# A change to a kernel

A Trainium2 kernel in raw Bass. Each change is traced through the code before it is run; then its result is given, and at the end why.

## The inputs

From the reference program:

~~~python
kernel_name = 'mk_gnn_resnorm_d1_gnn_r8_0c3a28'
_drawn_inputs = setup_inputs
def setup_inputs(seed: int=0):
    np.random.seed(seed)
    _w = jnp.asarray
    def _rec_inputs():
        import jax
        import jax.numpy as jnp
        _gk = jax.random.key(seed)
        x = -0.000202 + 1 * jax.random.normal(jax.random.fold_in(_gk, 1), (12500, 128), jnp.float32)
        src = jax.random.randint(jax.random.fold_in(_gk, 2), (200000,), 0, 12500, jnp.int32)
        dst = jnp.minimum((12500 * jax.random.uniform(jax.random.fold_in(_gk, 3), (200000,)) ** 2.0).astype(jnp.int32), 99999)
        _o = jnp.argsort(dst, stable=True)
        src = src[_o]
        dst = dst[_o]
        edge_attr_128 = 7.68618e-05 + 1.00005 * jax.random.normal(jax.random.fold_in(_gk, 11), (200000, 128), jnp.float32)
        return (x, src, dst, edge_attr_128)
    x, src, dst, edge_attr_128 = _rec_inputs()
    def _L0_gnn_setup():
        import jax, jax.numpy as jnp
        import numpy as np
        HIDDEN = 128
        HEADS = 8
        HEAD_DIM = HIDDEN // HEADS
        N_NODES = 6250
        N_EDGES = 62500
        key = jax.random.key(seed)
        ks = jax.random.split(key, 12)
        s = 1.0 / np.sqrt(HIDDEN)
        inp = {'edge_state': jax.random.normal(ks[0], (N_NODES, HIDDEN), jnp.float32), 'lg_edge_index': jax.random.randint(ks[1], (2, N_EDGES), 0, N_NODES, jnp.int64), 'angle_emb': jax.random.normal(ks[2], (N_EDGES, HIDDEN), jnp.float32), 'Wq': jax.random.normal(ks[3], (HIDDEN, HIDDEN), jnp.float32) * s, 'bq': jnp.zeros((HIDDEN,), jnp.float32), 'Wk': jax.random.normal(ks[4], (HIDDEN, HIDDEN), jnp.float32) * s, 'bk': jnp.zeros((HIDDEN,), jnp.float32), 'Wv': jax.random.normal(ks[5], (HIDDEN, HIDDEN), jnp.float32) * s, 'bv': jnp.zeros((HIDDEN,), jnp.float32), 'We': jax.random.normal(ks[6], (HIDDEN, HIDDEN), jnp.float32) * s, 'Wskip': jax.random.normal(ks[7], (HIDDEN, HIDDEN), jnp.float32) * s, 'bskip': jnp.zeros((HIDDEN,), jnp.float32), 'Wbeta': jax.random.normal(ks[8], (3 * HIDDEN, 1), jnp.float32) * s, 'ln_gamma': jnp.ones((HIDDEN,), jnp.float32), 'ln_beta': jnp.zeros((HIDDEN,), jnp.float32)}
        return inp
    _L0_gnn_all = _L0_gnn_setup()
    _L0_gnn_in = {k: v for k, v in _L0_gnn_all.items() if k in ('Wq', 'bq', 'Wk', 'bk', 'Wv', 'bv', 'We', 'Wskip', 'bskip', 'Wbeta', 'ln_gamma', 'ln_beta')}
    del _L0_gnn_all
    return {'x': x, 'src': src, 'dst': dst, 'edge_attr_128': edge_attr_128, 'L0_gnn_Wq': _L0_gnn_in['Wq'], 'L0_gnn_bq': _L0_gnn_in['bq'], 'L0_gnn_Wk': _L0_gnn_in['Wk'], 'L0_gnn_bk': _L0_gnn_in['bk'], 'L0_gnn_Wv': _L0_gnn_in['Wv'], 'L0_gnn_bv': _L0_gnn_in['bv'], 'L0_gnn_We': _L0_gnn_in['We'], 'L0_gnn_Wskip': _L0_gnn_in['Wskip'], 'L0_gnn_bskip': _L0_gnn_in['bskip'], 'L0_gnn_Wbeta': _L0_gnn_in['Wbeta'], 'L0_gnn_ln_gamma': _L0_gnn_in['ln_gamma'], 'L0_gnn_ln_beta': _L0_gnn_in['ln_beta']}
def setup_inputs(seed=0):
    import zlib
    import numpy as np
    out = dict(_drawn_inputs(seed))
    spreads = {'L0_gnn_bq': (0.0, 0.386),
     'L0_gnn_bk': (0.0, 0.8),
     'L0_gnn_bv': (0.0, 0.1),
     'L0_gnn_bskip': (0.0, 0.1),
     'L0_gnn_ln_gamma': (1.0, 0.2),
     'L0_gnn_ln_beta': (0.0, 0.1)}
    factors = {}
    for name, (base, spread) in spreads.items():
        noise = np.random.default_rng([zlib.crc32(name.encode()), seed]).standard_normal(out[name].shape)
        drawn = base * np.exp(spread * noise) if base else spread * noise
        out[name] = jnp.asarray(drawn.astype(out[name].dtype))
    for name, factor in factors.items():
        out[name] = (out[name] * factor).astype(out[name].dtype)
    return out
~~~

## The kernel

This version passes the check below. Parts that the changes do not touch are left out, as marked.

~~~python
import math
from contextlib import ExitStack
import concourse.bass as bass
from concourse import mybir
F32 = mybir.dt.float32
BF16 = mybir.dt.bfloat16
I32 = mybir.dt.int32
ALU = mybir.AluOpType
ACT = mybir.ActivationFunctionType
AX_X = mybir.AxisListType.X
RMAX = bass.bass_isa.ReduceOp.max
P = 128
H = 8
D = 16
C = H * D
N_NODES = 12500
N_EDGES = 200000
TILES_G = 4
EDGES_G = TILES_G * P
TILES_Q = 2 * TILES_G
PAIRS = 2 * -(-N_EDGES // (4 * EDGES_G))
GROUPS = 2 * PAIRS
TILES = GROUPS * TILES_G
EDGES = TILES * P
BLOCKS = 99
ROWS = BLOCKS * P
OUT_BLOCKS = 98
AC = C + H
PAIR = TILES_Q * P
FP = PAIRS // 2
FK = GROUPS // FP
LAG = 4
KEPT = 112
EPS = 1e-5
RANGE = 60.0
BIG = 1e30
TB = 3
TSLOTS = 3
ROUND = 4
KVQ_DMAS = 6
W_DMAS = 6
ZERO_DMAS = 11
ZERO_W = BLOCKS * AC // ZERO_DMAS
UNITS = OUT_BLOCKS // 2
ALL_UNITS = UNITS + 2
UW = 2 * P
CG = C + 1
STAGES = ("xr", "seen", "gate", "keep", "mix", "inv1", "off1", "unit", "turn", "bend", "back", "rows", "spread", "inv2",
          "off2", "norm", "out")
IN_LOOP = (0, 1, 1, 1, 2, 1, 1, 1, 1, 1, 2, 1, 2, 1, 1, 1, 2)
BEHIND = (0, 1, 1, 1, 1, 1, 1, 1, 1, 1, 1, 1, 1, 1, 1, 1, 2)
STEPS = PAIRS + 28
def plan():
    at, ready = {}, []
    p0 = 0
    for u in range(ALL_UNITS):
        if u < UNITS:
            done = PAIRS * math.sqrt(min(1.0, (u + 1) * UW / N_NODES))
            p0 = max(p0 + 1, math.ceil(done + 5.2))
            if p0 < PAIRS + 4:
                p0 += p0 % 2
            ready.append(min(GROUPS, 2 * p0 - 8))
        else:
            p0 += 1
        step = p0
        for stage, near, far in zip(STAGES, IN_LOOP, BEHIND):
            step += near if step + near <= PAIRS else far
            at.setdefault(stage, {}).setdefault(step, []).append(u)
    last = max(max(steps) for steps in at.values())
    assert last < STEPS and max(ready) == GROUPS
    return at, ready
def build(nc, xT, x, eaT, srcT, dstT, dst, edgeT, w, out):
    ctx = ExitStack()
    with ctx:
        def sb(name, shape, dt=F32):
            return ctx.enter_context(nc.sbuf_tensor(name, shape, dt))
        def ps(name, shape):
            return ctx.enter_context(nc.psum_tensor(name, shape, F32))
        def sem(name):
            return ctx.enter_context(nc.semaphore(name))
        kv_tab = nc.dram_tensor("kv_tab", (ROWS, 2 * C), F32).ap()
        q_tab = nc.dram_tensor("q_tab", (ROWS, C), F32).ap()
        sum_tab = nc.dram_tensor("sum_tab", (ROWS, AC), F32).ap()
        first_tab = nc.dram_tensor("first_tab", (GROUPS, AC), F32).ap()
        max_tab = nc.dram_tensor("max_tab", (ROWS, H), F32).ap()
        rel_row = nc.dram_tensor("rel_row", (1, EDGES), BF16).ap()
        e_ps = [ps(f"e_ps{u}", [P, 512]) for u in range(2)]
        q_ps = [ps(f"q_ps{u}", [P, 512]) for u in range(2)]
        sum_ps = [ps(f"sum_ps{u}", [P, 512]) for u in range(2)]
        max_ps = ps("max_ps", [P, 512])
        neg_ps = max_ps[:, 256:257]
        wt_ps = ps("wt_ps", [P, 512])
        row_id = wt_ps[:, 256:257]
        wt = wt_ps[:, 0:2 * TILES_Q * H].rearrange("p (a t h) -> p a t h", a=4, t=TILES_G)
        w_kvq = sb("w_kvq", [P, 3 * C])
        b_kvq = sb("b_kvq", [P, 3 * C])
        we = sb("we", [P, C])
        wskip = sb("wskip", [P, CG])
        skip_row = sb("skip_row", [1, CG])
        skip_junk = sb("skip_junk", [P, C])
        bskip = sb("bskip", [P, C])
# ... lines 102 to 123 left out
        lows = sb("lows", [P, PAIRS])
        spread = sb("spread", [P, 4])
        wide = sb("wide", [P, 1], I32)
        kv = sb("kv", [P, 4, TILES_G, 2 * C])
# ... lines 128 to 186 left out
        def part(*shape):
            size = 1
            for n in shape:
                size *= n
            view = logit[:, carve[0]:carve[0] + size]
            carve[0] += size
            if len(shape) == 1:
                return view
            names = ["a", "b", "c"][:len(shape)]
            return view.rearrange(f"p ({' '.join(names)}) -> p {' '.join(names)}", **dict(zip(names, shape)))
        ring = part(ROUND, TILES_Q * H)
        u_sum = part(4, 2, AC)
# ... lines 199 to 201 left out
        u_bent = part(3, 2, P)
        u_row = part(4, 2, C)
        u_junk = part(2, C)
        u_rz = part(8, 2, H)
# ... lines 206 to 263 left out
        hotne_ok = sem("hotne_ok")
        disten_ok = sem("disten_ok")
        negm_ok = sem("negm_ok")
        exp_ok = sem("exp_ok")
        denom_ok = sem("denom_ok")
        rowid_ok = sem("rowid_ok")
        sums_ok = sem("sums_ok")
        kve_ok = sem("kve_ok")
        prod_ok = sem("prod_ok")
        logit_ok = sem("logit_ok")
        top_ok = sem("top_ok")
        negp_ok = sem("negp_ok")
        max_ok = sem("max_ok")
        hoten_ok = sem("hoten_ok")
        wv_ok = sem("wv_ok")
        rows_st = [sem(f"rows_st{p}") for p in range(2)]
        load_free = sem("load_free")
        edge_ld = sem("edge_ld")
        gap_ok = sem("gap_ok")
        again_ok = sem("again_ok")
        put_ok = sem("put_ok")
        mask_ok = sem("mask_ok")
        lower_ok = sem("lower_ok")
        end_ok = sem("end_ok")
        negs_ok = sem("negs_ok")
        scales_ok = sem("scales_ok")
        firsts_ld = sem("firsts_ld")
        firsts_ok = sem("firsts_ok")
        base_ld = sem("base_ld")
        fix_mm = sem("fix_mm")
        fix_ok = sem("fix_ok")
        fix_st = sem("fix_st")
        sums_st = sem("sums_st")
        rows_ld = [sem(f"rows_ld{p}") for p in range(2)]
        rows_out = [sem(f"rows_out{p}") for p in range(2)]
        spot_ld = sem("spot_ld")
        spot_mm = sem("spot_mm")
        spot_ev = sem("spot_ev")
        spot_out = sem("spot_out")
        xr_mm = sem("xr_mm")
        turn_mm = sem("turn_mm")
        back_mm = sem("back_mm")
        xr_ev = sem("xr_ev")
        gexp_ok = sem("gexp_ok")
        keep_ok = sem("keep_ok")
        unit_ok = sem("unit_ok")
        bend_ok = sem("bend_ok")
        row_ev = sem("row_ev")
        norm_ok = sem("norm_ok")
        den_ok = sem("den_ok")
        rz_ok = sem("rz_ok")
        att_ok = sem("att_ok")
        score_ok = sem("score_ok")
        gden_ok = sem("gden_ok")
        beta_ok = sem("beta_ok")
        gate_ready = sem("gate_ready")
        mix_ok = sem("mix_ok")
        bn_ok = [sem(f"bn_ok{k}") for k in range(2)]
        mv_ok = [sem(f"mv_ok{k}") for k in range(2)]
        inv_ok = [sem(f"inv_ok{k}") for k in range(2)]
        log_ok = [sem(f"log_ok{k}") for k in range(2)]
        eps_ok = sem("eps_ok")
        off_ok = [sem(f"off_ok{k}") for k in range(2)]
        ident2_ok = sem("ident2_ok")
        h_ld = sem("h_ld")
        h_st = sem("h_st")
        h_pe = sem("h_pe")
        h_act = sem("h_act")
        h_dve = sem("h_dve")
# ... lines 333 to 348 left out
        sum_rows = sum_tab.rearrange("(b p) c -> p b c", p=P)
        out_rows = out.rearrange("(b p) c -> p b c", p=P)
        dst_line = dst.rearrange("(one e) -> one e", one=1)
        later_rows = sum_tab[1:ROWS, :]
# ... lines 353 to 356 left out
        G_OWN, G_EXP, G_WV, G_DVE = 4, 18, 20, 23
        H_DVE, H_ACT, H_PE = 14, 10, 3
        at, ready = plan()
        SPOT_STEP = [t for t, us in at["xr"].items() if UNITS in us][0]
        def due(stage, t):
            return at[stage].get(t, [])
        def height(u):
            return P if u < UNITS else FP
        def unit_sums(u):
            return u_sum[:, u % 4, :, :] if u < UNITS else base[:, 2 * (u - UNITS):2 * (u - UNITS) + 2, :]
        xr_to = sum_ps[0][:, AC:AC + 2 * CG].rearrange("p (k c) -> p k c", k=2)
        turn_to = sum_ps[1][:, AC:AC + UW].rearrange("p (k c) -> p k c", k=2)
# ... lines 369 to 371 left out
        def back_to(u):
            return late_to if back_step[u] >= PAIRS + 2 else turn_to
        @block.sync
        def _(sp):
# ... lines 376 to 379 left out
            def table_load(i, j):
                sp.dma_start(xt_buf[:, j, :], xT[:, bass.ds((i * TSLOTS + j) * (TB * P), TB * P)]
                             ).then_inc(xt_ld[j], 16)
            def table_store(i, j):
                sp.wait_ge(tab_ev, (i * TSLOTS + j + 1) * TB)
                rows = bass.ds((i * TSLOTS + j) * TB, TB)
                sp.dma_start(kv_rows[:, rows, :], tab_buf[:, j, :, 0:2 * C]).then_inc(tab_st[j], 16)
                sp.dma_start(q_rows[:, rows, :], tab_buf[:, j, :, 2 * C:3 * C]).then_inc(tab_st[j], 16)
# ... lines 388 to 414 left out
            def window(g):
                return sp.value_load(dst_all[0:1, g * TILES_G:g * TILES_G + 1], min_val=0, max_val=N_NODES)
            def load_edges(q):
                if q >= 2:
                    sp.wait_ge(e_ok, 2 * q - 2)
                sp.dma_start(ea[:, q % 2, :], eaT[:, q * PAIR:(q + 1) * PAIR]).then_inc(ea_ld[q % 2], 16)
            def load_row(q):
                if q >= 2:
                    sp.wait_ge(hotne_ok, 2 * q - 2)
                sp.dma_start(row_b[:, q % 2, :], rel_row[:, q * PAIR:(q + 1) * PAIR].to_broadcast([P, PAIR])
                             ).then_inc(row_ld[q % 2], 16)
            def load_queries(q):
                nodes = [window(2 * q + u) for u in range(2)]
                if q >= 2:
                    sp.wait_ge(q_ok, 2 * q - 2)
                    sp.sem_inc(load_free, 1)
                for u in range(2):
                    sp.dma_start(q_win[:, 2 * (q % 2) + u, :], q_tab[bass.ds(nodes[u], P), :]
                                 ).then_inc(qw_ld[q % 2], 16)
            def store(g):
                w0 = window(g)
                if g:
                    sp.wait_ge(sums_st, 16 * g)
                else:
                    sp.wait_ge(zero_st, 32)
                sp.sem_inc(store_free, 1)
                sp.wait_ge(sums_ok, g + 1)
                sp.dma_start(later_rows[bass.ds(w0, KEPT), :], sums[1:1 + KEPT, g % 4, :]).then_inc(sums_st, 16)
            def store_first(q):
                par = q % 2
                sp.dma_start(first_tab[2 * q:2 * q + 2, :].rearrange("(one u) c -> one u c", one=1),
                             sums[0:1, 2 * par:2 * par + 2, :]).then_inc(rows_st[par], 16)
            def load_firsts():
                for p in range(2):
                    sp.wait_ge(rows_st[p], 16 * (PAIRS // 2))
                sp.dma_start(firsts[:, :, :], first_tab.rearrange("(p k) c -> p k c", k=FK)).then_inc(firsts_ld, 16)
            def load_unit(u):
                sp.wait_ge(sums_st, 16 * ready[u])
                if u >= 4:
                    sp.wait_ge(mix_ok, u - 3)
                if u >= 8:
                    sp.wait_ge(back_mm, u - 7)
                if u >= 2:
                    sp.wait_ge(att_ok, u - 1)
                    sp.wait_ge(xr_mm, u - 1)
                sp.dma_start(u_sum[:, u % 4, :, :], sum_rows[:, 2 * u:2 * u + 2, :]).then_inc(rows_ld[u % 2], 16)
                sp.dma_start(u_xt[:, u % 8, :, :], xT[:, u * UW:(u + 1) * UW].rearrange("p (k c) -> p k c", k=2)
                             ).then_inc(rows_ld[u % 2], 16)
            def store_unit(u):
                sp.wait_ge(norm_ok, u + 1)
                sp.dma_start(out_rows[:, 2 * u:2 * u + 2, :], u_row[:, u % 4, :, :]).then_inc(rows_out[u % 2], 16)
            with sp.If(grouped):
                for q in range(2):
                    load_edges(q)
                    load_row(q)
                    load_queries(q)
                sp.wait_ge(zeros_ok, 1)
                for row in (0, ROWS - P):
                    sp.dma_start(sum_tab[row:row + P, :], zeros[:, 0:AC]).then_inc(zero_st, 16)
                load_row(2)
                for q in range(2, STEPS):
                    if q < PAIRS:
                        load_edges(q)
                    if 4 <= q < PAIRS + 4:
                        store(2 * q - 8)
                    if q < PAIRS:
                        load_queries(q)
                    if q + 1 < PAIRS:
                        load_row(q + 1)
                    if 4 <= q < PAIRS + 4:
                        store(2 * q - 7)
                        store_first(q - 4)
                    if q == PAIRS + 4:
                        load_firsts()
                    for u in due("xr", q):
                        if u < UNITS:
                            load_unit(u)
                    for u in due("out", q):
                        if u < UNITS:
                            store_unit(u)
                for p in range(2):
                    sp.wait_ge(rows_out[p], 16 * ((UNITS + 1 - p) // 2))
                sp.wait_ge(spot_out, 16 * FK)
            sp.wait_ge(wide_ok, 1)
            general = sp.value_load(wide[0:1, 0:1], min_val=0, max_val=1)
            with sp.If(general):
                for k in range(ZERO_DMAS):
                    sp.dma_start(sum_zero[:, k * ZERO_W:(k + 1) * ZERO_W], zeros[:, :]).then_inc(g_init, 16)
                sp.wait_ge(g_low_ok, 1)
                sp.dma_start(max_tab.rearrange("(p j) h -> p (j h)", p=P), g_low).then_inc(g_init, 16)
                def tile_load(t):
                    sp.dma_start(g_ea, eaT[:, bass.ds(t * P, P)]).then_inc(g_ld, 16)
                    sp.dma_start(g_dst, dst_line[:, bass.ds(t * P, P)].to_broadcast([P, P])).then_inc(g_ld, 16)
                tile_load(0)
                with sp.Fori(1, TILES) as t:
                    for k in range(2):
                        sp.wait_ge(g_io[k], 16 * t)
                    tile_load(t)
                sp.wait_ge(g_init, 16 * (ZERO_DMAS + 1))
                for k in range(2):
                    sp.wait_ge(g_io[k], 16 * TILES)
                with sp.Fori(0, OUT_BLOCKS) as b:
                    sp.dma_start(h_sum, sum_tab[bass.ds(b * P, P), :]).then_inc(h_ld, 16)
                    sp.dma_start(h_xt, xT[:, bass.ds(b * P, P)]).then_inc(h_ld, 16)
                    sp.wait_ge(h_act, H_ACT * b + H_ACT)
                    sp.sem_inc(store_free, 1)
                    sp.dma_start(out[bass.ds(b * P, P), :], h_row).then_inc(h_st, 16)
                    sp.wait_ge(h_st, 16 * b + 16)
                    sp.sem_inc(store_free, 1)
        @block.gpsimd
        def _(pool):
            pool.memset(zeros[:, :], 0.0).then_inc(zeros_ok, 1)
            pool.iota(iota_pn[:, :], [[-1, P]], base=0, channel_multiplier=1,
                      allow_small_or_imprecise_dtypes=True).then_inc(iota_ok, 1)
            pool.iota(iota_n[:, :], [[1, P]], base=0, channel_multiplier=0,
                      allow_small_or_imprecise_dtypes=True).then_inc(iota_ok, 1)
# ... lines 531 to 538 left out
            for j in range(TSLOTS):
                pool.wait_ge(tab_st[j], 32 * tab_rounds)
            def gather(q):
                par = q % 2
                for u in range(2):
                    s = 2 * par + u
                    if q >= 2:
                        pool.wait_ge(kve_ok, 2 * q + u - 3)
                    for t in range(TILES_G):
                        tile = (2 * q + u) * TILES_G + t
                        pool.indirect_dma_start(
                            out=kv[:, s, t, :], out_offset=None, in_=kv_tab[:, :],
                            in_offset=bass.IndirectOffsetOnAxis(ap=src_all[:, tile:tile + 1], axis=0),
                        ).then_inc(kv_ld[s], 16)
            with pool.If(grouped):
                pool.wait_ge(ix_ld, 16)
                for q in range(PAIRS):
                    gather(q)
                pool.wait_ge(kve_ok, GROUPS - 2)
                for k in range(FK):
                    pool.indirect_dma_start(
                        out=spot_x[:, k, :], out_offset=None, in_=x[:, :],
                        in_offset=bass.IndirectOffsetOnAxis(ap=edge_i[:, 0, k:k + 1], axis=0),
                    ).then_inc(spot_ld, 16)
                pool.wait_ge(sums_st, 16 * GROUPS)
                for k in range(FK):
                    pool.indirect_dma_start(
                        out=base[:, k, :], out_offset=None, in_=sum_tab[:, :],
                        in_offset=bass.IndirectOffsetOnAxis(ap=edge_i[:, 0, k:k + 1], axis=0),
                    ).then_inc(base_ld, 16)
            pool.wait_ge(wide_steps, 2)
            pool.partition_all_reduce(spread[:, 2:4], spread[:, 0:2], P, RMAX).then_inc(spread_ok, 1)
            with pool.If(grouped):
                pool.wait_ge(put_ok, 1)
                for p in range(2):
                    pool.wait_ge(rows_out[p], 16 * ((UNITS + 1 - p) // 2))
                for k in range(FK):
                    u = UNITS + k // 2
                    if k % 2 == 0:
                        pool.wait_ge(norm_ok, u + 1)
                    pool.indirect_dma_start(
                        out=out[:, :], out_offset=bass.IndirectOffsetOnAxis(ap=put_i[:, k:k + 1], axis=0),
                        in_=u_row[0:FP, u % 4, k % 2, :], in_offset=None, bounds_check=OUT_BLOCKS * P - 1, oob_is_err=False,
                    ).then_inc(spot_out, 16)
            pool.wait_ge(wide_ok, 1)
            general = pool.value_load(wide[0:1, 0:1], min_val=0, max_val=1)
            with pool.If(general):
                def tile_rows(t):
                    pool.sem_inc(g_go, 1)
                    pool.tensor_copy(g_idx[:, 0:1], src_all[:, bass.ds(t, 1)]).then_inc(g_idx_ok, 1)
                    pool.tensor_copy(g_idx[:, 1:2], dst_all[:, bass.ds(t, 1)]).then_inc(g_idx_ok, 1)
                    pool.wait_ge(g_idx_ok, 2 * t + 2)
                    pool.sem_inc(g_go, 1)
                    for k, (to, table, col) in enumerate(((g_kv, kv_tab, 0), (g_q, q_tab, 1), (g_old, sum_tab, 1),
                                                          (g_old_max[:, :], max_tab, 1))):
                        pool.indirect_dma_start(
                            out=to, out_offset=None, in_=table[:, :],
                            in_offset=bass.IndirectOffsetOnAxis(ap=g_idx[:, col:col + 1], axis=0),
                        ).then_inc(g_get[k], 16)
                    pool.wait_ge(g_dve, G_DVE * (t + 1))
                    pool.sem_inc(g_go, 1)
                    for k, (table, of) in enumerate(((sum_tab, g_new), (max_tab, g_max[:, :]))):
                        pool.indirect_dma_start(
                            out=table[:, :], out_offset=bass.IndirectOffsetOnAxis(ap=g_put[:, :], axis=0),
                            in_=of, in_offset=None, bounds_check=ROWS - 1, oob_is_err=False,
                        ).then_inc(g_io[k], 16)
                pool.wait_ge(ix_ld, 16)
                pool.wait_ge(g_init, 16 * (ZERO_DMAS + 1))
                tile_rows(0)
                with pool.Fori(1, TILES) as t:
# ... lines 609 to 612 left out
        def _(pe):
            pe.wait_ge(w_ok, 1)
            def table_step(i, j, reuse):
                pe.wait_ge(xt_ld[j], 16 * (i + 1))
                for b in range(TB):
                    if reuse:
                        pe.wait_ge(tab_ev, (i * TSLOTS + j - 1) * TB + b + 1)
                    pe.matmul(tab_banks[b][:, 0:3 * C], xt_buf[:, j, b * P:(b + 1) * P], w_kvq[:, :],
                              start=True, stop=True).then_inc(tab_mm, 1)
# ... lines 622 to 656 left out
            def top_row(q, par, copied=None):
                pe.wait_ge(top_ok, q + 1)
                if copied is not None:
                    pe.wait_ge(negp_ok, q)
                    pe.wait_ge(negm_ok, copied)
                pe.transpose(max_ps[0:1, 0:P], top[:, par:par + 1], ident[:, :]).then_inc(topT_ok, 1)
            def max_spread(q, par, read, copied=None):
                pe.wait_ge(max_ok, q + 2)
                pe.wait_ge(negp_ok, read)
                if copied is not None:
                    pe.wait_ge(negm_ok, copied)
                pe.matmul(neg_ps, ones_f[:, :], neg_max[:, par:par + 1], start=True, stop=True
                          ).then_inc(maxb_ok, 1)
            seen = {"xr": 0, "turn": 0, "back": 0}
            def project(u, t):
                m = height(u)
                if u < UNITS:
                    pe.wait_ge(rows_ld[u % 2], 32 * (u // 2 + 1))
                else:
                    pe.wait_ge(spot_ev, u - UNITS + 1)
                pe.wait_ge(sums_ok, min(2 * t - 3, GROUPS))
                if u:
# ... lines 679 to 682 left out
                mm.then_inc(xr_mm, 1)
                seen["xr"] = u + 1
            def turn_free(t):
                pe.wait_ge(sums_ok, min(2 * t - 2, GROUPS))
                if seen["turn"]:
                    pe.wait_ge(bend_ok, seen["turn"])
                if seen["back"]:
                    pe.wait_ge(row_ev, seen["back"])
            def turn(u, t):
                m = height(u)
                pe.wait_ge(unit_ok, u + 1)
                turn_free(t)
                for k in range(2):
                    mm = pe.transpose(turn_to[:, k, 0:m], u_mix[0:m, u % 3, k, :], ident[0:m, 0:m])
                mm.then_inc(turn_mm, 1)
                seen["turn"] = u + 1
# ... lines 699 to 710 left out
            def node_sums(q, par, u, first_use=False):
                g = 2 * q + u
                s = 2 * par + u
                if u == 0:
                    if seen["xr"]:
                        pe.wait_ge(xr_ev, seen["xr"])
                    for n in due("xr", q + 1):
                        project(n, q + 1)
                else:
                    if seen["turn"]:
                        pe.wait_ge(bend_ok, seen["turn"])
                    if seen["back"]:
                        pe.wait_ge(row_ev, seen["back"])
                    for n in due("turn", q + 1):
                        turn(n, q + 1)
                    for n in due("back", q + 1):
                        turn_back(n, q + 1)
                pe.wait_ge(hoten_ok, g + 1)
# ... lines 729 to 735 left out
                mm.then_inc(sum_ok, 1)
            def step(q, par, i, sums=True, first_use=False, last=False, top=True, spread=True):
                if sums:
                    for u in range(2):
                        node_sums(q - 1, 1 - par, u, first_use)
                if not last:
                    for u in range(2):
                        edge_part(q + 1, 1 - par, u, i + par, False)
                if not last:
                    for u in range(2):
                        q_spread(q + 1, 1 - par, u, i + par, False)
                if spread:
                    max_spread(q - LAG + 1, 1 - par, q - 1, q - LAG + 1)
                if top:
                    top_row(q - 1, 1 - par, min(max(q - LAG + 2, 1), PAIRS - LAG))
            with pe.If(grouped):
# ... lines 752 to 759 left out
                for u in range(2):
                    q_spread(1, 1, u, 0, False)
                step(1, 1, 0, first_use=True, top=False, spread=False)
                step(2, 0, 1, spread=False)
                step(3, 1, 1, spread=False)
                for i in range(1, rounds - 1):
                    for k in range(ROUND):
                        step(ROUND * i + k, k % 2, (ROUND // 2) * i + k // 2)
                for q in range(PAIRS - ROUND, PAIRS):
                    step(q, q % 2, q // 2, last=q == PAIRS - 1, spread=q - LAG + 1 < PAIRS - LAG)
                for u in range(2):
                    node_sums(PAIRS - 1, 1, u)
                top_row(PAIRS - 1, 1, PAIRS - LAG)
                max_spread(PAIRS - 1, 1, PAIRS, PAIRS - LAG)
                def fix_sums():
                    pe.wait_ge(mask_ok, 2 * FK + 2)
                    pe.wait_ge(prod_ok, GROUPS)
                    pe.wait_ge(firsts_ok, 2)
                    for k in range(FK):
                        for m in range(FK):
                            mm = pe.matmul(q_ps[k // 2][0:FP, (k % 2) * AC:(k % 2 + 1) * AC], alike[:, m, k:GROUPS:FK],
                                           firsts[:, m, :], start=(m == 0), stop=(m == FK - 1))
                        mm.then_inc(fix_mm, 1)
                def spot_turn():
                    pe.wait_ge(spot_ld, 16 * FK)
                    pe.wait_ge(kve_ok, GROUPS)
                    for k in range(FK):
                        mm = pe.transpose(spot_to[:, k, :], spot_x[:, k, :], ident[0:FP, 0:FP])
                    mm.then_inc(spot_mm, 1)
                for t in range(PAIRS + 1, STEPS):
                    for n in due("xr", t):
                        project(n, t)
                    for n in due("turn", t):
                        turn(n, t)
                    for n in due("back", t):
                        turn_back(n, t)
                    if t == SPOT_STEP - 3:
# ... lines 797 to 822 left out
        def _(act):
# ... lines 824 to 829 left out
            def edge_distance(q, u, first_use=False):
                g = 2 * q + u
                if not first_use:
                    act.wait_ge(hoten_ok, g - 1)
                for t in range(TILES_G):
                    last = act.activation(dist_en[:, u, t, :], iota_n[:, :], ACT.Abs,
                                          bias=neg_rel[:, bass.ds(g * TILES_G + t, 1)])
                last.then_inc(disten_ok, 1)
            def edge_one_hot(q, par, u, reuse):
                g = 2 * q + u
                act.wait_ge(disten_ok, g + 1)
                if reuse:
                    act.wait_ge(sum_ok, g - 3)
                act.activation(hot_en[:, 2 * par + u, :, :], dist_en[:, u, :, :], ACT.Relu, bias=1.0, scale=-1.0
                               ).then_inc(hoten_ok, 1)
            def maximum_out(m, cols):
                act.wait_ge(maxb_ok, m + 1)
                act.copy(used_b[:, cols], neg_ps).then_inc(negm_ok, 1)
# ... lines 848 to 850 left out
                if q:
                    act.wait_ge(wv_ok, 2 * q)
                act.wait_ge(hotne_ok, min(2 * q + 4, GROUPS))
                scores = ring[:, q % ROUND, :].rearrange("p (t h) -> p t h", h=H)
                act.activation(wt[:, 2 * par:2 * par + 2, :, :].rearrange("p a t h -> p (a t) h"), scores,
                               ACT.Exp, bias=used_b[:, q:q + 1]).then_inc(exp_ok, 1)
                if reuse:
                    act.wait_ge(sum_ok, 2 * q - 2)
                act.activation(wv[:, 2 * par:2 * par + 2, :, C:AC].rearrange("p a t h -> p (a t) h"), scores,
                               ACT.Exp, bias=used_b[:, q:q + 1]).then_inc(denom_ok, 1)
            def sums_out(q, par, u, i=None):
                g = 2 * q + u
                act.wait_ge(sum_ok, g + 1)
                if i is not None:
                    act.wait_ge(sums_st, 16 * (g - 3))
                    act.wait_ge(rows_st[par], 16 * i)
                act.copy(sums[:, 2 * par + u, :], sum_ps[u][:, 0:AC]).then_inc(sums_ok, 1)
            def see(u):
                m = height(u)
                act.wait_ge(xr_mm, u + 1)
                if u >= 3:
                    act.wait_ge(mix_ok, u - 2)
                act.copy(u_xr[0:m, u % 3, :, :], xr_to[0:m, :, :]).then_inc(xr_ev, 1)
            def bend(u):
                m = height(u)
                act.wait_ge(turn_mm, u + 1)
                if u >= 3:
                    act.wait_ge(back_mm, u - 2)
                act.activation(u_bent[:, u % 3, :, 0:m], turn_to[:, :, 0:m], ACT.Relu, bias=beta_ln[:, :], scale=gamma[:, :]
                               ).then_inc(bend_ok, 1)
            def fetch_rows(u):
                m = height(u)
                act.wait_ge(back_mm, u + 1)
                if u >= 4:
                    act.wait_ge(rows_out[u % 2], 16 * ((u - 4) // 2 + 1))
                act.copy(u_row[0:m, u % 4, :, :], back_to(u)[0:m, :, :]).then_inc(row_ev, 1)
            def gate_exp(u):
                m = height(u)
                act.wait_ge(xr_ev, u + 1)
                act.wait_ge(score_ok, u + 1)
                for k in range(2):
                    last = act.activation(u_gate[0:m, 1, u % 8, k:k + 1], u_gate[0:m, 0, u % 8, k:k + 1], ACT.Exp,
                                          scale=-1.0, bias=u_xr[0:m, u % 3, k, C:CG])
                last.then_inc(gexp_ok, 1)
            def keep(u):
                m = height(u)
                act.wait_ge(gate_ready, u + 1)
                for k in range(2):
                    last = act.mul(unit_sums(u)[0:m, k, 0:C], unit_sums(u)[0:m, k, 0:C], u_gate[0:m, 4, u % 8, k:k + 1])
                last.then_inc(keep_ok, 1)
            def inverse(u, which):
                m = height(u)
                s = 2 * (u % 8)
                act.wait_ge(mv_ok[which], u + 1)
                act.activation(u_log[0:m, which, u % 8, :], u_mv[0:m, which, s:s + 2, 1], ACT.Ln, bias=eps_b[0:m, :]
                               ).then_inc(log_ok[which], 1)
                act.wait_ge(log_ok[which], u + 1)
                act.activation(u_inv[0:m, which, u % 8, :], u_log[0:m, which, u % 8, :], ACT.Exp, scale=-0.5
                               ).then_inc(inv_ok[which], 1)
            def normal(u, which, rows, done):
                m = height(u)
                act.wait_ge(off_ok[which], u + 1)
                for k in range(2):
                    last = act.activation(rows[0:m, k, :], rows[0:m, k, :], ACT.Identity,
                                          bias=u_off[0:m, which, u % 8, k:k + 1], scale=u_inv[0:m, which, u % 8, k:k + 1])
                last.then_inc(done, 1)
            def banks_out(t):
                for u in due("seen", t):
                    see(u)
                for u in due("bend", t):
                    bend(u)
                for u in due("rows", t):
                    fetch_rows(u)
            def unit_part(t):
                for u in due("seen", t):
                    gate_exp(u)
                for u in due("keep", t):
                    keep(u)
                for u in due("inv1", t):
                    inverse(u, 0)
                for u in due("inv2", t):
                    inverse(u, 1)
                for u in due("unit", t):
                    normal(u, 0, u_mix[:, u % 3, :, :], unit_ok)
                for u in due("norm", t):
                    normal(u, 1, u_row[:, u % 4, :, :], norm_ok)
            def spot_out_of_bank():
                act.wait_ge(spot_mm, 1)
                for v in range(2):
                    u = UNITS + v
                    act.wait_ge(back_mm, u - 7)
                    act.copy(u_xt[:, u % 8, :, 0:FP], spot_to[:, 2 * v:2 * v + 2, :]).then_inc(spot_ev, 1)
            def step(q, par, i, first=None):
                stores = first is None or first >= 2
                if stores:
                    for u in range(2):
                        sums_out(q - 2, par, u, i - 1 if first is None else None)
                banks_out(q)
                if first is None and q > LAG:
                    maximum_out(q - LAG, slice(q, q + 1))
                edge_distance(q, 0, first == 0)
                edge_one_hot(q, par, 0, first is None or first >= 2)
                edge_distance(q, 1, first == 0)
                unit_part(q)
                if first == 0:
                    act.wait_ge(maxb_ok, 1)
                    act.copy(used_b[:, 0:LAG + 1], neg_ps.to_broadcast([P, LAG + 1])).then_inc(negm_ok, 1)
                weights(q, par, q - LAG + 1 if first is None else 1, first is None or first >= 2)
                edge_one_hot(q, par, 1, first is None or first >= 2)
            with act.If(grouped):
                for q in range(ROUND):
                    step(q, q % 2, 0, q)
                for i in range(1, rounds - 1):
                    for k in range(ROUND):
                        step(ROUND * i + k, k % 2, (ROUND // 2) * i + k // 2)
                for q in range(PAIRS - ROUND, PAIRS):
                    step(q, q % 2, q // 2)
                def end_scales():
                    act.wait_ge(maxb_ok, PAIRS - LAG + 1)
                    act.copy(neg_end[:, :], neg_ps).then_inc(end_ok, 1)
                    act.wait_ge(end_ok, 1)
                    act.wait_ge(negs_ok, 3)
                    act.activation(scales[:, :], negs[:, :], ACT.Exp, scale=-1.0, bias=neg_end[0:FP, :]
                                   ).then_inc(scales_ok, 1)
                for t in range(PAIRS, STEPS):
                    if t < PAIRS + 2:
                        for u in range(2):
# ... lines 978 to 1016 left out
        def _(dve):
# ... lines 1018 to 1025 left out
            def table_round(i, reuse=True):
                for j in range(TSLOTS):
                    if reuse:
                        dve.wait_ge(tab_st[j], 32 * i)
                    for b in range(TB):
                        dve.wait_ge(tab_mm, (i * TSLOTS + j) * TB + b + 1)
                        dve.tensor_tensor(tab_buf[:, j, b, :], tab_banks[b][:, 0:3 * C], b_kvq[:, :],
                                          ALU.add).then_inc(tab_ev, 1)
# ... lines 1034 to 1117 left out
            def logits(q, par, u):
                g = 2 * q + u
                dve.wait_ge(prod_ok, g + 1)
                if q >= ROUND:
                    dve.wait_ge(denom_ok, q - ROUND + 1)
                dve.tensor_reduce(ring[:, q % ROUND, u * (TILES_G * H):(u + 1) * (TILES_G * H)],
                                  prod[:, u, :].rearrange("p (h d) -> p h d", d=D), AX_X, ALU.add).then_inc(logit_ok, 1)
            def pair_top(q, par, reuse=True):
                dve.wait_ge(logit_ok, 2 * q + 2)
                if reuse:
                    dve.wait_ge(topT_ok, q - 1)
                dve.tensor_reduce(top[:, par:par + 1], ring[:, q % ROUND, :], AX_X,
                                  ALU.max).then_inc(top_ok, 1)
                dve.tensor_reduce(lows[:, bass.ds(q, 1)], ring[:, q % ROUND, :], AX_X,
                                  ALU.min, negate=True).then_inc(lows_ok, 1)
            def pair_max(q, par, spread):
                dve.wait_ge(topT_ok, q + 1)
                dve.wait_ge(max_ok, q + 1)
                dve.tensor_reduce(neg_pair[:, :], max_ps[0:1, 0:P], AX_X, ALU.max, negate=True).then_inc(negp_ok, 1)
                dve.wait_ge(negp_ok, q + 1)
                if spread is not None:
                    dve.wait_ge(maxb_ok, spread)
                dve.tensor_tensor(neg_max[:, par:par + 1], neg_max[:, 1 - par:2 - par], neg_pair[:, :],
                                  ALU.min).then_inc(max_ok, 1)
# ... lines 1142 to 1151 left out
            def node_one_hot(q, par, u, i, reuse=True):
                g = 2 * q + u
                if u == 0:
                    dve.wait_ge(row_ld[par], 16 * (i + 1))
                if reuse:
                    dve.wait_ge(q_ok, g - 3)
                dve.tensor_tensor(hot_ne[:, 2 * par + u, :], row_b[:, par, u * EDGES_G:(u + 1) * EDGES_G],
                                  row_id.to_broadcast([P, EDGES_G]), ALU.is_equal).then_inc(hotne_ok, 1)
            def attention(u):
                m = height(u)
                rows = unit_sums(u)
                if u < UNITS:
                    dve.wait_ge(rows_ld[u % 2], 32 * (u // 2 + 1))
                else:
                    dve.wait_ge(fix_ok, FK)
                dve.tensor_scalar(u_rz[0:m, u % 8, :, :], rows[0:m, :, C:AC], 1e-30, None, ALU.max).then_inc(den_ok, 1)
                dve.wait_ge(den_ok, u + 1)
                dve.reciprocal(u_rz[0:m, u % 8, :, :], u_rz[0:m, u % 8, :, :]).then_inc(rz_ok, 1)
                dve.wait_ge(rz_ok, u + 1)
                by_head = rows[0:m, :, 0:C].rearrange("p k (h d) -> p k h d", d=D)
                dve.tensor_tensor(by_head, by_head, u_rz[0:m, u % 8, :, :].unsqueeze(3).to_broadcast([m, 2, H, D]),
                                  ALU.mult).then_inc(att_ok, 1)
                dve.wait_ge(att_ok, u + 1)
                if u:
                    dve.wait_ge(score_ok, u)
                for k in range(2):
                    last = dve.tensor_tensor_reduce(u_junk[0:m, k, :], rows[0:m, k, 0:C], w_out[0:m, :], 1.0, 0.0, ALU.mult,
                                                    ALU.add, u_gate[0:m, 0, u % 8, k:k + 1])
                last.then_inc(score_ok, 1)
            def gate(u):
                m = height(u)
                dve.wait_ge(gexp_ok, u + 1)
                dve.tensor_scalar(u_gate[0:m, 2, u % 8, :], u_gate[0:m, 1, u % 8, :], 1.0, None, ALU.add).then_inc(gden_ok, 1)
                dve.wait_ge(gden_ok, u + 1)
                dve.reciprocal(u_gate[0:m, 3, u % 8, :], u_gate[0:m, 2, u % 8, :]).then_inc(beta_ok, 1)
                dve.wait_ge(beta_ok, u + 1)
                dve.tensor_scalar(u_gate[0:m, 4, u % 8, :], u_gate[0:m, 3, u % 8, :], -1.0, 1.0, ALU.mult, ALU.add
                                  ).then_inc(gate_ready, 1)
            def statistics(u, which, rows):
                m = height(u)
                s = 2 * (u % 8)
                for k in range(2):
                    last = dve.bn_stats(u_bn[0:m, which, s + k, :], rows[0:m, k, :])
                last.then_inc(bn_ok[which], 1)
                dve.wait_ge(bn_ok[which], u + 1)
                for k in range(2):
                    last = dve.bn_aggr(u_mv[0:m, which, s + k, :], u_bn[0:m, which, s + k, :])
                last.then_inc(mv_ok[which], 1)
            def offset(u, which):
                m = height(u)
                s = 2 * (u % 8)
                dve.wait_ge(inv_ok[which], u + 1)
                dve.scalar_tensor_tensor(u_off[0:m, which, u % 8, :], u_mv[0:m, which, s:s + 2, 0], -1.0,
                                         u_inv[0:m, which, u % 8, :], ALU.mult, ALU.mult).then_inc(off_ok[which], 1)
            def mix(u):
                m = height(u)
                dve.wait_ge(keep_ok, u + 1)
                if u >= 3:
                    dve.wait_ge(turn_mm, u - 2)
                for k in range(2):
                    last = dve.scalar_tensor_tensor(u_mix[0:m, u % 3, k, :], u_xr[0:m, u % 3, k, 0:C],
                                                    u_gate[0:m, 3, u % 8, k:k + 1], unit_sums(u)[0:m, k, 0:C],
                                                    ALU.mult, ALU.add)
                last.then_inc(mix_ok, 1)
                dve.wait_ge(mix_ok, u + 1)
                statistics(u, 0, u_mix[:, u % 3, :, :])
            def row_spread(u):
                dve.wait_ge(row_ev, u + 1)
                statistics(u, 1, u_row[:, u % 4, :, :])
            def unit_part(t):
                for u in due("gate", t):
                    gate(u)
                for u in due("off1", t):
                    offset(u, 0)
                for u in due("off2", t):
                    offset(u, 1)
                for u in due("mix", t):
                    mix(u)
                for u in due("spread", t):
                    row_spread(u)
                for u in due("xr", t):
                    attention(u)
            def step(q, par, i, first=None, ahead=True):
                reuse = first is None or first >= 2
                for u in range(2):
                    keys_values(q, par, u, i, reuse)
                for u in range(2):
                    products(q, par, u, first == 0)
                for u in range(2):
                    logits(q, par, u)
                pair_top(q, par, reuse)
                if first is None or first >= 3:
                    pair_max(q - 2, par, q - 3 if first is None else None)
                if first == 0:
                    pair_max(0, 0, None)
                for u in range(2):
                    weighted(q, par, u, reuse)
                if ahead:
                    for u in range(2):
                        node_one_hot(q + 2, par, u, i + 1)
                unit_part(q)
            with dve.If(grouped):
                dve.tensor_copy(row_id, part_id[:, :]).then_inc(rowid_ok, 1)
                dve.wait_ge(rowid_ok, 1)
                for q in range(2):
                    for u in range(2):
                        node_one_hot(q, q, u, 0, False)
                for k in range(FK):
                    dve.tensor_scalar(alike[:, k, :], first_b[0:FP, :], edge_f[:, 0, k:k + 1], None, ALU.is_equal
                                      ).then_inc(mask_ok, 1)
                    dve.tensor_scalar(lower[:, k, :], first_b[0:FP, :], edge_f[:, 0, k:k + 1], BIG, ALU.is_ge,
                                      ALU.mult).then_inc(mask_ok, 1)
                for c in range(2):
                    dve.tensor_scalar(own[:, c, :], pair_id[:, :], float(c), None, ALU.is_equal).then_inc(mask_ok, 1)
                for q in range(ROUND):
                    step(q, q % 2, q // 2, q)
                for i in range(1, rounds - 1):
                    for k in range(ROUND):
                        step(ROUND * i + k, k % 2, (ROUND // 2) * i + k // 2)
                for q in range(PAIRS - ROUND, PAIRS):
                    step(q, q % 2, q // 2, ahead=q + 2 < PAIRS)
                pair_max(PAIRS - 2, 0, PAIRS - LAG)
                pair_max(PAIRS - 1, 1, PAIRS - LAG)
                def own_scales():
# ... lines 1276 to 1285 left out
                    dve.wait_ge(lows_ok, PAIRS)
                    dve.tensor_reduce(spread[:, 1:2], lows[:, :], AX_X, ALU.max).then_inc(wide_steps, 1)
                def scale_firsts():
                    dve.wait_ge(scales_ok, 1)
                    dve.wait_ge(firsts_ld, 16)
                    for c in range(2):
                        dve.tensor_scalar(firsts[:, 2 * c:2 * c + 2, :], firsts[:, 2 * c:2 * c + 2, :], scales[:, c:c + 1],
                                          None, ALU.mult).then_inc(firsts_ok, 1)
                    dve.wait_ge(end_ok, 1)
                    dve.tensor_scalar(spread[:, 0:1], neg_end[:, :], -1.0, None, ALU.mult).then_inc(wide_steps, 1)
                def fix_base():
                    dve.wait_ge(base_ld, 16 * FK)
                    for k in range(FK):
                        dve.wait_ge(fix_mm, k + 1 if k % 2 else k + 2)
                        dve.scalar_tensor_tensor(base[:, k, :], base[:, k, :], scales[:, 2 + k:3 + k],
                                                 q_ps[k // 2][0:FP, (k % 2) * AC:(k % 2 + 1) * AC], ALU.mult, ALU.add
                                                 ).then_inc(fix_ok, 1)
                for t in range(PAIRS, STEPS):
                    if t == PAIRS + 1:
                        own_scales()
# ... lines 1306 to 1310 left out
            with dve.Else():
                dve.memset(spread[:, 0:2], BIG).then_inc(wide_steps, 2)
            dve.wait_ge(spread_ok, 1)
            dve.tensor_tensor(spread[:, 0:1], spread[:, 2:3], spread[:, 3:4], ALU.add).then_inc(wide_steps, 1)
            dve.wait_ge(wide_steps, 3)
            dve.tensor_scalar(wide[:, :], spread[:, 0:1], RANGE, 0.0, ALU.is_le, ALU.is_equal).then_inc(wide_ok, 1)
            dve.wait_ge(wide_ok, 1)
            general = dve.value_load(wide[0:1, 0:1], min_val=0, max_val=1)
            def general_tile(t):
                done = [0]
                def link(ins):
                    done[0] += 1
                    ins.then_inc(g_dve, 1)
                    dve.wait_ge(g_dve, G_DVE * t + done[0])
# ... lines 1325 to 1370 left out
                    def tied(ins, k):
                        ins.then_inc(h_dve, 1)
                        dve.wait_ge(h_dve, H_DVE * b + k)
# ... lines 1374 to 1397 left out
_WEIGHTS = ("Wq", "bq", "Wk", "bk", "Wv", "bv", "We", "Wskip", "bskip", "Wbeta", "ln_gamma", "ln_beta")
def kernel(**inputs):
# ... lines 1400 to 1422 left out
    for name in _WEIGHTS:
        a = np.ascontiguousarray(inputs["L0_gnn_" + name])
        arrays["w_" + name] = a.reshape(-1) if name == "Wbeta" else a
    nc = bacc.Bacc("TRN2", target_bir_lowering=False, num_devices=1)
    aps = {n: nc.dram_tensor(n, a.shape, mybir.dt.from_np(a.dtype), kind="ExternalInput").ap()
           for n, a in arrays.items()}
    out = nc.dram_tensor("out", (OUT_BLOCKS * P, C), F32, kind="ExternalOutput").ap()
# ... lines 1430 to 1434 left out
~~~

## The check

Each version is built for the chip and then run in the instruction-level simulator with its race detector on. The run must end, and the outputs must be finite and agree with the reference within bounds. A version can fail by a data race, a semaphore race, a deadlock, NaN or inf, wrong values, a read of memory that it has not written, or a refusal by the build. The simulator fills memory that was never written with NaN and refuses most reads of bytes that still belong to an earlier tile.

## Change 1, to the kernel above

~~~diff
--- before.py
+++ after.py
@@ -47,9 +47,8 @@
 CG = C + 1
 STAGES = ("xr", "seen", "gate", "keep", "mix", "inv1", "off1", "unit", "turn", "bend", "back", "rows", "spread", "inv2",
           "off2", "norm", "out")
-IN_LOOP = (0, 1, 1, 1, 2, 1, 1, 1, 1, 1, 2, 1, 2, 1, 1, 1, 2)
-BEHIND = (0, 1, 1, 1, 1, 1, 1, 1, 1, 1, 1, 1, 1, 1, 1, 1, 2)
-STEPS = PAIRS + 28
+DELTAS = (0, 1, 0, 1, 0, 1, 0, 1, 1, 1, 0, 1, 0, 1, 0, 1, 1)
+STEPS = PAIRS + 20
 def plan():
     at, ready = {}, []
     p0 = 0
@@ -63,8 +62,8 @@
         else:
             p0 += 1
         step = p0
-        for stage, near, far in zip(STAGES, IN_LOOP, BEHIND):
-            step += near if step + near <= PAIRS else far
+        for stage, delta in zip(STAGES, DELTAS):
+            step += delta
             at.setdefault(stage, {}).setdefault(step, []).append(u)
     last = max(max(steps) for steps in at.values())
     assert last < STEPS and max(ready) == GROUPS
@@ -1219,6 +1218,10 @@
                 dve.wait_ge(row_ev, u + 1)
                 statistics(u, 1, u_row[:, u % 4, :, :])
             def unit_part(t):
+                for u in due("spread", t):
+                    row_spread(u)
+                for u in due("xr", t):
+                    attention(u)
                 for u in due("gate", t):
                     gate(u)
                 for u in due("off1", t):
@@ -1227,10 +1230,6 @@
                     offset(u, 1)
                 for u in due("mix", t):
                     mix(u)
-                for u in due("spread", t):
-                    row_spread(u)
-                for u in due("xr", t):
-                    attention(u)
             def step(q, par, i, first=None, ahead=True):
                 reuse = first is None or first >= 2
                 for u in range(2):
~~~

### Trace

1. The diff, hunk by hunk.
 - Hunk 1: `IN_LOOP` and `BEHIND` become one `DELTAS`, and `STEPS` goes from PAIRS + 28 to PAIRS + 20.
 - Hunk 2: `plan` adds `delta` without the PAIRS test, so every `at[stage]` moves, and with it `back_step`.
 - Hunk 3: in the Vector `unit_part`, `row_spread` and `attention` go ahead of `gate`, `offset`, `mix`. They touch u_row, u_bn, u_mv, u_sum, u_rz, u_gate.

2. Constants: PAIRS = 2·98 = 196, GROUPS = 392, UNITS = 49, STEPS = 216. Offsets from xr: seen 1, gate 1, keep 2, mix 2, inv1 3, off1 3, unit 4, turn 5, bend 6, back 6, rows 7, spread 7, inv2 8, off2 8, norm 9, out 10.

3. Does the plan still fit? The p0 rule is untouched. Unit 0: 28.05 + 5.2 gives 34. Unit 1: 46. Near the end, units 43 to 48 get 192, 194, 196, 198, 200, 202, and the spot units 203 and 204. The last out is 214 < 216, and ready[48] = min(392, 396) = 392. The assertion holds and every loop up to STEPS covers 214.

4. Can Vector and Scalar block each other inside a step? Scalar runs `unit_part(t)` before `weights(t)`; Vector runs its own after `weighted(t)`. Scalar must therefore never need Vector's `unit_part(t)`. Keep (2) needs gate (1), inv1 (3) needs mix (2), unit (4) off1 (3), inv2 (8) spread (7), norm (9) off2 (8), gate_exp (1) attention (0): all one step back. The zero deltas between these two are Vector after Scalar (gate after gate_exp, mix after keep, both offsets, spread after rows). No cycle here.

5. PE: `turn_back(n, q + 1)` now falls in the step of its bend. At unit 0, turn is PE step 39, bend Scalar step 40, back PE step 40. Scalar's `banks_out(40)` comes after `sums_out(38)`, which needs PE step 39 and sums_st for 74 groups, stored by SP at step 40 at the latest. None needs PE step 40. The existing `pe.wait_ge(bend_ok, seen["turn"])` already had this reach.

6. PSUM sharing of `turn_to` with sum_ps[1]: bend at 40 follows `sums_out(38, u=1)`, whose sum_ok covers the sum matmuls issued after the turn. The next matmuls there wait bend_ok and row_ev. In-loop xr steps are even, so turns are odd and backs even. With spacing 2, the next turn is at 41 and waits row_ev of rows at 41. No bank overlap.

7. Does SP stall too early? `store_unit` at SP step q waits norm_ok from Scalar step q-1, formerly q-2. That needs Vector off2 at q-2, whose `node_one_hot(q)` needs row q, issued at SP step q-1. PE step q-2 loads edges q-1, also issued. Scalar's `sums_out(q-3)` needs sums_st 16·(2q-8), also stored. It does not close a loop.

8. Slot reuse: `mix` of unit 50 (206) waits turn of 47 (205); `bend` of 50 (210) waits back of 47 (206); `fetch_rows` of 50 (211) waits the store of 46 (208). `load_unit` keeps mix_ok, back_mm, att_ok, xr_mm. The eight-deep arrays live no longer than before.

9. The reorder: `row_spread` writes which=1 of u_bn, `mix` which=0, each with its own bn_ok. `attention` writes u_gate row 0 of another unit than `gate` does. Counters rise by unit in order, so no wait can be met by another unit's increment.

10. The tail. From 198, backs go to `late_to`: first is unit 43, p0 = 192, back 198. The earlier plan gave 199 as the first late one. Could that bank still be in use? Its definition and turn_back are left out. Scalar's bend at 198 follows inv1 of unit 44 at 197, which waits Vector's mix at 196, after weighted(195) and both final `pair_max`. Main-loop Vector reads of PSUM are thus finished. Where `end_scales` and `fix_sums` are called is left out.

11. Does Vector at t now needing Scalar at t (formerly t-1) trap these tail helpers? `own_scales` at 197 needs Vector up to 196 and Scalar's copies into `used_b`, the last in its step 195. `load_firsts` at SP 200 precedes that step's store of unit 42. `fix_base`, `scale_firsts` and `end_scales` sit in omitted lines. `spot_out_of_bank` waits back_mm 42 and 43, met by backs at 194 and 196.

12. Weighing: no fault follows from printed lines. The riskiest new access is the back transposes into sum_ps[1] in the bend's own step, closed by `pe.wait_ge(bend_ok, seen["turn"])`. The remaining doubt is tail helper placement, a possible cycle or bank clash near step 197 to 203. A pass is forecast.

Verdict before the run: it passes the check (chance of passing: 79 in 100).

### Result

The version failed with a semaphore race.

~~~text
SemaphoreRace: Activation (I-39317) waits for semaphore $182 rows_out1 >= 352, which can be met by SP (I-14897) (incremented it to 352) and also by SP (I-14901) (incremented it to 368): on hardware the wait may pass after either.
~~~

## Trying a fix

The wait is Scalar's `fetch_rows(47)`: 16·((47 − 4)//2 + 1) = 352, the odd stores through unit 43. SP stores unit 43 at step 202 (352) and unit 45 at step 206 (368); rows of 47 come at 207. `norm(45)` is at 205, so store 45 does not follow the wait. Before, both fell at 211, with `fetch_rows` first. `DELTAS` removed that order. Nor does store 45 follow store 43's completion: the last `load_unit`, of 48, is issued before store 43. The waits of 48 and 49 for 368 have the same slip: stores 46 (208) and 47 (210) are released by norms at 207 and 209, before rows at 209 and 210. Each store must follow its parity's previous completion. `store_unit` can supply that for every unit without moving the plan.

~~~diff
--- before.py
+++ after.py
@@ -461,4 +461,6 @@
                              ).then_inc(rows_ld[u % 2], 16)
             def store_unit(u):
+                if u >= 2:
+                    sp.wait_ge(rows_out[u % 2], 16 * (u // 2))
                 sp.wait_ge(norm_ok, u + 1)
                 sp.dma_start(out_rows[:, 2 * u:2 * u + 2, :], u_row[:, u % 4, :, :]).then_inc(rows_out[u % 2], 16)
~~~

Store 45 now waits for rows_out1 >= 352, and stores 46 and 47 wait for 368, so each increment follows those counted by Scalar. The new waits count only stores already issued by SP, and the next increment comes after them, so they bring neither a race nor a cycle. No buffer or semaphore is added. The remaining risk is a tail fault hidden so far, in the late bank or the left-out helper placement. Chance of passing: 84 in 100.

The patched version passed the check.

The pass confirms that the added wait in `store_unit` removes the reported race; the waits of 48 and 49 were not tested alone, and the patched version was not run on a chip. It is a cure that keeps the change, but a store no longer overlaps the previous one of its parity. "with `fetch_rows` first" rests on the left-out tail loop and is only likely. "Each store must follow" is too strong: store 48 likely already comes after the fetch of 50.

## Why change 1 failed

For DMA increments like these, a later increment on a counted semaphore is safe only when it is ordered after the wait or after the increments that the wait counted. The message applies that rule; before the change, the first of the two orders likely protected these lines. The Trainium skill's DMA page adds that two DMAs in flight on one semaphore can fill each other's count, so on a chip Scalar could overwrite `u_row` slot 3 while its store still reads it.

The trace in hindsight. Step 8 met the semaphore itself, "`fetch_rows` of 50 (211) waits the store of 46 (208)", and compared steps for that one unit. It never asked which later store feeds the same counter.

Step 9 says of the Vector reorder: "Counters rise by unit in order, so no wait can be met by another unit's increment." That holds for increments by one compute engine. It does not hold for `rows_out`, which DMA completions raise and two slots share, and no step made the separate check for it.

The printed code had the answer. Step 3 gives p0 196 and 200 for units 45 and 47; with the offsets of step 2, norm(45) is at 205 and the fetch of 47 at 207. Nothing printed made SP wait for store 43 before it issued store 45. Step 12 named a PSUM access as the riskiest and found no fault in the printed lines. The p0 values in step 3 hold. Step 1 says that every `at[stage]` moves. That is false for `xr` and `seen`, whose offsets of 0 and 1 are the same under both plans, but the race does not turn on it.

To carry over. When a schedule change moves stores or the waits that count their completions, list for each DMA semaphore the next DMA that increments it, and check that this one is ordered after the wait or after the completions that the wait counts.
